# A change to a kernel

A Trainium2 kernel in raw Bass. Each change is traced through the code before it is run; then its result is given, and at the end why.

## The inputs

From the reference program:

~~~python
kernel_name = 'mk_hybrid_d1_jaxref_r8_b79f65'
~~~

The reference program's inputs, by name, type and shape:

~~~text
L0_attn_a_x: float32 [1, 2048, 128]
L0_attn_a_Wq: float32 [128, 128]
L0_attn_a_Wk: float32 [128, 128]
L0_attn_a_Wv: float32 [128, 128]
L0_attn_a_Wo: float32 [128, 128]
L0_attn_b_Wq: float32 [256, 128]
L0_attn_b_Wkv_down: float32 [64, 128]
L0_attn_b_Wk_up: float32 [256, 64]
L0_attn_b_Wv_up: float32 [256, 64]
L0_attn_b_Wo: float32 [128, 256]
L0_ffn_wi_w: float32 [512, 128]
L0_ffn_wo_w: float32 [128, 512]
L0_ffn_lora_As: float32 [8, 16, 128]
L0_ffn_lora_Bs: float32 [8, 512, 16]
L0_ffn_top_k_indices: int32 [2]
L0_ffn_top_k_values: float32 [2]
~~~

## The kernel

This version passes the check below. Lines that stand in the diff are not repeated here, as marked.

~~~python
import numpy as np
import concourse.bass as bass
from concourse import mybir
from contextlib import ExitStack
def build(nc, x_in, a_wqT, a_wkT, a_wv, a_woT, b_wqT, b_wdT, b_wkT, b_wvT, b_woT,
          wiT, woT, lora_a, lora_bT, top_idx, top_val, row_expert, out):
    f32, f16, i32 = mybir.dt.float32, mybir.dt.float16, mybir.dt.int32
    ALU, ACT, AX = mybir.AluOpType, mybir.ActivationFunctionType, mybir.AxisListType.X
    ds = bass.ds
    P = 128
    N, D = x_in.shape
    TT = N // P
    BK = 512
    TB = BK // P
    NB = TT // TB
    EPS = 1e-5
# ... lines 17 to 22 stand in the diff
    NCH = N // QC
    QT = QC // P
# ... lines 25 to 33 stand in the diff
    E2 = 2
    ER = lora_a.shape[0]
    ctx = ExitStack()
    with ctx:
        def sb(name, shape, dt=f32):
            return ctx.enter_context(nc.sbuf_tensor(name, shape, dt))
        def sem(name):
            return ctx.enter_context(nc.semaphore(name))
        x = sb("x", [P, TT, D])
        awq, awk, awv, awo = (sb(n, [P, D]) for n in ("awq", "awk", "awv", "awo"))
        bwq, bwd, bwk = sb("bwq", [P, H * HD]), sb("bwd", [P, LR]), sb("bwk", [LR, H * HD])
        bwv, bwo = sb("bwv", [LR, H * HD]), sb("bwo", [P, HG, D])
        wi, wo = sb("wi", [P, F]), sb("wo", [P, FT, D])
        la, lb = sb("la", [ER, D]), sb("lb", [ER, F])
        idx_i, rowx = sb("idx_i", [ER, E2], i32), sb("rowx", [ER, 1])
        tv = sb("tv", [P, E2])
        ident, zero16 = sb("ident", [P, P]), sb("zero16", [P, BK], f16)
        ones = sb("ones", [P, HD])
        idx_f, pick = sb("idx_f", [ER, E2]), sb("pick", [ER, E2])
        lbx = sb("lbx", [ER, E2, F])
# ... lines 54 to 59 stand in the diff
        cmat, t1, zs = sb("cmat", [P, D]), sb("t1", [P, D]), sb("zs", [P, D])
        zmax, zsum, zrec = sb("zmax", [P, 1]), sb("zsum", [P, 1]), sb("zrec", [P, 1])
        ze, zn = sb("ze", [P, D]), sb("zn", [P, D])
        ntm, mix = sb("ntm", [P, D]), sb("mix", [P, D])
        r0, r1 = sb("r0", [P, 2, BK]), sb("r1", [P, 2, BK])
# ... lines 65 to 123 stand in the diff
            for b in range(NB):
                sp.wait_ge(s_xf, NB + b + 2)
                sp.dma_start(nat(out)[:, b * TB:(b + 1) * TB, :], x[:, b * TB:(b + 1) * TB, :]).then_inc(s_out, 16)
            sp.wait_ge(s_out, 16 * NB)
        @block.gpsimd
        def _(gp):
            gp.memset(ident[:, :], 0.0).then_inc(s_gp, 1)
            gp.wait_ge(s_gp, 1)
            gp.affine_select(out=ident[:, :], in_=ident[:, :], compare_op=ALU.not_equal, fill=1.0,
                             base=0, pattern=[[-1, P]], channel_multiplier=1).then_inc(s_const, 1)
            gp.memset(ones[:, :], 1.0).then_inc(s_const, 1)
            gp.memset(zero16[:, :], 0.0).then_inc(s_const, 1)
            gp.wait_ge(s_const, 3)
            gp.memset(Ks[SK:SR, :, :], 1.0).then_inc(s_ones, 1)
            gp.wait_ge(s_ones, 1)
            gp.wait_ge(s_az, 3)
            blocks = zs[:, :].rearrange("p (b j) -> p b j", j=AD)
            gp.affine_select(out=blocks, in_=blocks, compare_op=ALU.is_ge, fill=-1e30, base=0,
                             pattern=[[-AD, A_HEADS], [0, AD]], channel_multiplier=1).then_inc(s_gp, 1)
# ... lines 143 to 158 stand in the diff
        def _(act):
            for dst, src in ((la, lora_a), (lb, lora_bT), (wi, wiT)):
                act.dma_start(dst[:, :], src).then_inc(s_wf, 16)
            act.dma_start(wo[:, :, :], woT.rearrange("(t p) d -> p t d", p=P)).then_inc(s_wf, 16)
            act.dma_start(rowx[:, :], row_expert).then_inc(s_wf, 16)
            act.dma_start(idx_i[:, :], top_idx.partition_broadcast(ER)).then_inc(s_wf, 16)
            act.dma_start(tv[:, :], top_val.partition_broadcast(P)).then_inc(s_wf, 16)
# ... lines 166 to 190 stand in the diff
            for n in range(2 * HG * NB):
                act.wait_ge(s_qk, n + 1)
                act.copy(high[:, n // NB, (n % NB) * BK:(n % NB + 1) * BK], ps[:, n % 4, :]).then_inc(s_hi, 1)
            for n in range(KB // 2):
# ... lines 195 to 220 stand in the diff
            chain = [0]
            def link(ins):
# ... lines 223 to 284 stand in the diff
            dve.wait_ge(s_ze, 1)
# ... lines 286 to 392 stand in the diff
                for t in range(b * TB, (b + 1) * TB):
                    last = mm(ps[:, b, (t % TB) * P:(t % TB + 1) * P], hT[:, t * P:(t + 1) * P], mix[:, :],
# ... lines 395 to 401 stand in the diff
            pe.wait_ge(s_xf, NB + 1)
            transposed(2)
            pe.wait_ge(s_hT, 3 * NB)
            pe.wait_ge(s_wb, 16 * 5)
            for b in range(NB):
# ... lines 407 to 414 stand in the diff
                   start=True, stop=True).then_inc(s_qk, 1)
            for n in range(KB // 2):
                if n >= 4:
                    pe.wait_ge(s_vc, n - 3)
                for k in range(2):
                    kb = 2 * n + k
                    last = mm(ps[:, 4 + n % 4, k * H * HD:(k + 1) * H * HD], latT[:, kb * P:(kb + 1) * P], bwv[:, :],
                              start=True, stop=True)
# ... lines 423 to 518 stand in the diff
    import concourse.bacc as bacc
    from concourse.bass_utils import run_bass_kernel_spmd
    a = {k: np.asarray(v) for k, v in inputs.items()}
    T = lambda v: np.ascontiguousarray(v.T)
    x = a["L0_attn_a_x"]
    experts, rank, d = a["L0_ffn_lora_As"].shape
    f = a["L0_ffn_lora_Bs"].shape[1]
    arrays = {
        "x_in": np.ascontiguousarray(x.reshape(-1, d)),
        "a_wqT": T(a["L0_attn_a_Wq"]), "a_wkT": T(a["L0_attn_a_Wk"]),
        "a_wv": np.ascontiguousarray(a["L0_attn_a_Wv"]), "a_woT": T(a["L0_attn_a_Wo"]),
        "b_wqT": T(a["L0_attn_b_Wq"]), "b_wdT": T(a["L0_attn_b_Wkv_down"]),
        "b_wkT": T(a["L0_attn_b_Wk_up"]), "b_wvT": T(a["L0_attn_b_Wv_up"]), "b_woT": T(a["L0_attn_b_Wo"]),
        "wiT": T(a["L0_ffn_wi_w"]), "woT": T(a["L0_ffn_wo_w"]),
        "lora_a": np.ascontiguousarray(a["L0_ffn_lora_As"].reshape(experts * rank, d)),
        "lora_bT": np.ascontiguousarray(a["L0_ffn_lora_Bs"].transpose(0, 2, 1).reshape(experts * rank, f)),
        "top_idx": np.ascontiguousarray(a["L0_ffn_top_k_indices"]),
        "top_val": np.ascontiguousarray(a["L0_ffn_top_k_values"]),
        "row_expert": np.repeat(np.arange(experts, dtype=np.float32), rank)[:, None],
    }
    nc = bacc.Bacc("TRN2", target_bir_lowering=False, num_devices=1)
    aps = [nc.dram_tensor(k, v.shape, mybir.dt.from_np(v.dtype), kind="ExternalInput").ap() for k, v in arrays.items()]
    out = nc.dram_tensor("out", arrays["x_in"].shape, mybir.dt.float32, kind="ExternalOutput").ap()
    build(nc, *aps, out)
    r = run_bass_kernel_spmd(nc, [arrays], core_ids=[0])
    return r.results[0]["out"].reshape(x.shape)
~~~

## The check

Each version is built for the chip and then run in the instruction-level simulator with its race detector on. The run must end, and the outputs must be finite and agree with the reference within bounds. A version can fail by a data race, a semaphore race, a deadlock, NaN or inf, wrong values, a read of memory that it has not written, or a refusal by the build. The simulator fills memory that was never written with NaN and refuses most reads of bytes that still belong to an earlier tile. The race detector takes semaphore waits and drains, with what follows from them, as order. Queue order serves between TensorE's matmuls and transposes, except in the row-tile case below; on another engine it does not order a compute instruction's write after an earlier compute instruction's read, whatever the distance. It also counts as data races, when nothing orders them, two engines on one PSUM bank and 32-partition quadrant, reads included; two matmuls from different row tiles of one tiling mode into one bank and quadrant; and two Pool instructions in which different Q7 cores both read or both write the same 16 partitions, the cores being counted from each operand's start partition. A wait on an engine's compute instruction covers its earlier compute instructions. Most reads of SBUF or PSUM bytes last written under another tensor's name are refused, padding included.

## Change 1, to the kernel above

~~~diff
--- before.py
+++ after.py
@@ -17,6 +17,7 @@
     A_HEADS = 16
     AD = D // A_HEADS
     H, HD, LR = 8, 32, b_wdT.shape[1]
+    HPG = 4
     HG = 2
     SCALE = float(HD) ** -0.5
     QC = 256
@@ -25,9 +26,10 @@
     KB = N // P
     KP = KB // 2
     SK = 3 * HD
-    MROW = 16 * 2 * QT
+    MROW = 16 * 2
     SR = SK + 2
     U = 8
+    SUM_SLOT = 5
     NM, NE = 2, 4
     F = wiT.shape[1]
     FT = F // P
@@ -54,6 +56,7 @@
         weff = sb("weff", [P, E2, F])
         stats, mean = sb("stats", [P, TT, 6]), sb("mean", [P, TT])
         std, rstd = sb("std", [P, TT]), sb("rstd", [P, TT])
+        diff, shift = sb("diff", [P, TT]), sb("shift", [P, TT])
         wide = sb("wide", [P, 2, N])
         h = wide[:, 0, :].rearrange("p (t d) -> p t d", d=D)
         hT = wide[:, 1, :]
@@ -65,59 +68,66 @@
         r = sb("r", [P, FT, BK])
         latT = sb("latT", [LR, N])
         high, low = sb("high", [P, 2 * HG, N], f16), sb("low", [P, 2 * HG, N], f16)
-        Qs, Ks = sb("Qs", [P, H, N], f16), sb("Ks", [P, H, N], f16)
+        Qs, Ks = sb("Qs", [P, NCH, H, QC], f16), sb("Ks", [P, H, N], f16)
         V = sb("V", [P, KB, H * HD])
         vst = sb("vst", [P, HG, 2, P])
         prob = high[:, :, :].bitcast(f32).rearrange("p s (h q) -> p (s h) q", q=QC).rearrange("p (k h) q -> p k h q", k=2)
         pair = low[:, 0:2, :].bitcast(f32).rearrange("p s (h q) -> p (s h) q", q=QC)
         mpart, mcol = sb("mpart", [P, H, U]), sb("mcol", [P, H * QT])
         mh, ml = sb("mh", [H * QT, P], f16), sb("ml", [H * QT, P], f16)
-        oraw, osum = sb("oraw", [P, BK]), sb("osum", [P, BK])
+        oraw, osum, orec = sb("oraw", [P, BK]), sb("osum", [P, BK]), sb("orec", [P, BK])
         oT = wide
         ps = ctx.enter_context(nc.psum_tensor("ps", [P, 8, BK], f32))
         MB0, EB0, OB, SB = 0, NM, NM + NE, NM + NE + 1
-        s_x, s_wa, s_wf, s_wb, s_out = (sem(n) for n in ("s_x", "s_wa", "s_wf", "s_wb", "s_out"))
-        s_gp, s_dv, s_ac = sem("s_gp"), sem("s_dv"), sem("s_ac")
+        HB0, YB = 4, 0
+        s_in = [sem(f"s_in{b}") for b in range(NB)]
+        s_wa, s_wf, s_wb, s_out = (sem(n) for n in ("s_wa", "s_wf", "s_wb", "s_out"))
+        s_gp, s_dv, s_shift = sem("s_gp"), sem("s_dv"), sem("s_shift")
         s_const, s_pick, s_weffp, s_weff = sem("s_const"), sem("s_pick"), sem("s_weffp"), sem("s_weff")
-        NLN = 4
         s_st, s_ve = sem("s_st"), sem("s_ve")
         s_std, s_h, s_tr, s_hT = sem("s_std"), sem("s_h"), sem("s_tr"), sem("s_hT")
         s_ap, s_az, s_am = sem("s_ap"), sem("s_az"), sem("s_am")
         s_ze, s_mask = sem("s_ze"), sem("s_mask")
         s_mixp, s_x1 = sem("s_mixp"), sem("s_x1")
-        s_hid, s_r0, s_r1, s_r, s_y, s_xf = (sem(n) for n in ("s_hid", "s_r0", "s_r1", "s_r", "s_y", "s_xf"))
+        s_hid, s_r0, s_r1, s_r, s_dn, s_xf = (sem(n) for n in ("s_hid", "s_r0", "s_r1", "s_r", "s_dn", "s_xf"))
         s_lat, s_latc, s_qk, s_hi, s_lo, s_vp, s_vc = (sem(n) for n in ("s_lat", "s_latc", "s_qk", "s_hi", "s_lo", "s_vp", "s_vc"))
-        s_stack, s_ones = sem("s_stack"), sem("s_ones")
+        s_stack, s_lows, s_ones = [sem(f"s_stack{g}") for g in range(HG)], sem("s_lows"), sem("s_ones")
         s_sm, s_maxed, s_mcol, s_mT, s_mneg, s_mrow = (sem(n) for n in ("s_sm", "s_maxed", "s_mcol", "s_mT", "s_mneg", "s_mrow"))
         s_se, s_p, s_pv, s_pair, s_sum, s_vst = (sem(n) for n in ("s_se", "s_p", "s_pv", "s_pair", "s_sum", "s_vst"))
-        s_acc, s_evac, s_oT = sem("s_acc"), sem("s_evac"), sem("s_oT")
+        s_evac, s_orec, s_oT = sem("s_evac"), sem("s_orec"), sem("s_oT")
+        s_norm = sem("s_norm")
         s_wop, s_x3 = sem("s_wop"), sem("s_x3")
         block = ctx.enter_context(nc.Block())
+        K_HIGH, K_LOW, Q_HIGH, Q_LOW = (0, 2), 1, (0, 1), 2
+        def stack_of(n, row, hd):
+            rows = slice(row * HD, (row + 1) * HD)
+            return Qs[rows, :, hd, :] if n else Ks[rows, hd, :]
         nat = lambda t: t.rearrange("(t p) d -> p t d", p=P)
         @block.sync
         def _(sp):
             for b in range(NB):
-                sp.dma_start(x[:, b * TB:(b + 1) * TB, :], nat(x_in)[:, b * TB:(b + 1) * TB, :]).then_inc(s_x, 16)
+                sp.dma_start(x[:, b * TB:(b + 1) * TB, :], nat(x_in)[:, b * TB:(b + 1) * TB, :]).then_inc(s_in[b], 16)
             for dst, src in ((awk, a_wkT), (awq, a_wqT), (awv, a_wv), (awo, a_woT)):
                 sp.dma_start(dst[:, :], src).then_inc(s_wa, 16)
             for dst, src in ((bwq, b_wqT), (bwd, b_wdT), (bwk, b_wkT), (bwv, b_wvT)):
                 sp.dma_start(dst[:, :], src).then_inc(s_wb, 16)
             sp.dma_start(bwo[:, :, :], b_woT.rearrange("(g p) d -> p g d", p=P)).then_inc(s_wb, 16)
-            for n, (stack, parts) in enumerate(((Ks, (high, low, high)), (Qs, (high, high, low)))):
-                for g in range(HG):
-                    slot = n * HG + g
+            for g in range(HG):
+                for n, (stack, rows) in enumerate(((Ks, K_HIGH), (Qs, Q_HIGH))):
+                    slot = 2 * g + n
                     sp.wait_ge(s_hi, NB * (slot + 1))
-                    sp.wait_ge(s_lo, NB * (slot + 1))
-                    for hh in range(H // HG):
-                        for row, part in enumerate(parts):
-                            sp.dma_start(stack[row * HD:(row + 1) * HD, g * 4 + hh, :],
-                                         part[hh * HD:(hh + 1) * HD, slot, :]).then_inc(s_stack, 16)
+                    for hh in range(HPG):
+                        for row in rows:
+                            dst = stack_of(n, row, HPG * g + hh)
+                            src = high[hh * HD:(hh + 1) * HD, slot, :]
+                            if n:
+                                src = src.rearrange("r (c q) -> r c q", q=QC)
+                            sp.dma_start(dst, src).then_inc(s_stack[g], 16)
             def max_rows(chunk):
                 sp.wait_ge(s_mneg, 2 * chunk + 2)
                 for row, part in ((SK, mh), (SK + 1, ml)):
-                    for t in range(QT):
-                        sp.dma_start(Qs[row:row + 1, :, ds(chunk * QC + t * P, P)],
-                                     part[t * H:(t + 1) * H, :]).then_inc(s_mrow, 16)
+                    dst = Qs[row:row + 1, ds(chunk, 1), :, :].rearrange("o c h q -> o (c h q)")
+                    sp.dma_start(dst, part[:, :]).then_inc(s_mrow, 16)
             max_rows(0)
             with sp.Fori(0, NCH - 1) as c:
                 max_rows(c + 1)
@@ -143,16 +153,15 @@
             gp.wait_ge(s_gp, 2)
             gp.affine_select(out=blocks, in_=blocks, compare_op=ALU.is_ge, fill=-1e30, base=AD - 1,
                              pattern=[[AD, A_HEADS], [0, AD]], channel_multiplier=-1).then_inc(s_mask, 1)
-            gp.wait_ge(s_stack, 16 * 2 * H * 3)
+            gp.wait_ge(s_lows, 2 * HG)
             gp.sem_inc(s_pair, HG)
-            G4 = 4
             with gp.Fori(0, NCH) as c:
                 with gp.Fori(0, KP) as p:
                     n = c * KP + p
                     for g in range(HG):
                         gp.wait_ge(s_p, n * U + (NE + 4 * g + 4))
                         gp.wait_ge(s_sum, n * HG + (g + 1))
-                        hs = slice(g * G4, (g + 1) * G4)
+                        hs = slice(g * HPG, (g + 1) * HPG)
                         gp.tensor_tensor(pair[:, hs, :], prob[:, 0, hs, :], prob[:, 1, hs, :],
                                          ALU.add).then_inc(s_pair, 1)
         @block.scalar
@@ -166,25 +175,26 @@
             def ln(k):
                 act.wait_ge(s_ve, k + 1)
                 act.activation(std[:, :], std[:, :], ACT.Sqrt).then_inc(s_std, 1)
-            def transposed(k):
-                for b in range(0, NB, 2):
+                act.wait_ge(s_shift, k + 1)
+                for t in range(TT // 2, TT):
+                    act.activation(h[:, t, :], x[:, t, :], ACT.Identity, bias=shift[:, t:t + 1],
+                                   scale=rstd[:, t:t + 1]).then_inc(s_norm, 1)
+                for b in range(NB // 2, NB):
                     act.wait_ge(s_tr, NB * k + b + 1)
+                    act.wait_ge(s_hT, NB * k + b)
                     act.copy(hT[:, b * BK:(b + 1) * BK], ps[:, b, :]).then_inc(s_hT, 1)
             def ffn(k):
                 with act.Fori(0, NB) as c:
                     for ft in range(FT):
                         act.wait_ge(s_hid, c * FT + (k * NB * FT + ft + 1))
                         act.wait_ge(s_r, c * FT + (k * NB * FT + ft + 1))
-                        act.activation(r0[:, ft % 2, :], ps[:, 2 * (ft % 2), :], ACT.Relu).then_inc(s_r0, 1)
+                        act.activation(r0[:, ft % 2, :], ps[:, HB0 + 2 * (ft % 2), :], ACT.Relu).then_inc(s_r0, 1)
             ln(0)
-            transposed(0)
             act.wait_ge(s_am, 1)
             act.activation(ze[:, :], zs[:, :], ACT.Exp, bias=zmax[:, :], accum_out=zsum[:, :]).then_inc(s_ze, 1)
             ln(1)
-            transposed(1)
             ffn(0)
             ln(2)
-            transposed(2)
             for b in range(NB):
                 act.wait_ge(s_lat, b + 1)
                 act.copy(latT[:, b * BK:(b + 1) * BK], ps[0:LR, 4 + b, :]).then_inc(s_latc, 1)
@@ -195,26 +205,37 @@
                 act.wait_ge(s_vp, n + 1)
                 act.copy(V[:, 2 * n:2 * n + 2, :].rearrange("p a b -> p (a b)"), ps[:, 4 + n % 4, :]).then_inc(s_vc, 1)
             act.sem_inc(s_p, NE)
-            with act.Fori(0, NCH) as c:
-                with act.Fori(0, KP) as p:
-                    n = c * KP + p
-                    for u in range(U):
-                        g, k, hp = u // 4, (u // 2) % 2, u % 2
-                        if u % 4 == 0:
-                            act.wait_ge(s_pair, n * HG + (g + 1))
-                        if u % 2 == 0:
-                            act.wait_ge(s_pv, n * 4 + (2 * g + k + 1))
-                        if u % 4 == 2:
-                            act.copy(vst[:, g, :, :], V[:, ds(p * 2, 2), g * P:(g + 1) * P]).then_inc(s_vst, 1)
-                        act.wait_ge(s_se, n * U + (u + 1))
-                        hs = slice(4 * g + 2 * hp, 4 * g + 2 * hp + 2)
-                        act.activation(prob[:, k, hs, :].rearrange("p a b -> p (a b)"), ps[:, EB0 + u % NE, :],
-                                       ACT.Exp, scale=SCALE).then_inc(s_p, 1)
-                act.wait_ge(s_acc, c + 1)
-                act.wait_ge(s_oT, c * HG + HG)
+            act.preload_act_table(ACT.Exp)
+            def exponentials(chunk, p, between=None):
+                n = chunk * KP + p
+                for u in range(U):
+                    g, k, hp = u // 4, (u // 2) % 2, u % 2
+                    if u % 4 == 0:
+                        act.wait_ge(s_pair, n * HG + (g + 1))
+                    if u % 2 == 0:
+                        act.wait_ge(s_pv, n * 4 + (2 * g + k + 1))
+                    if u % 4 == 2:
+                        act.copy(vst[:, g, :, :], V[:, ds(p * 2, 2), g * P:(g + 1) * P]).then_inc(s_vst, 1)
+                    act.wait_ge(s_se, n * U + (u + 1))
+                    hs = slice(HPG * g + 2 * hp, HPG * g + 2 * hp + 2)
+                    act.activation(prob[:, k, hs, :].rearrange("p a b -> p (a b)"), ps[:, EB0 + u % NE, :],
+                                   ACT.Exp, scale=SCALE).then_inc(s_p, 1)
+                    if between and u == SUM_SLOT:
+                        between()
+            def evacuate(chunk):
+                act.wait_ge(s_sum, chunk * HG * KP + (HG * KP + HG))
+                act.wait_ge(s_oT, chunk * HG + HG)
+                act.copy(osum[:, :], ps[:, SB, :]).then_inc(s_evac, 1)
                 act.copy(oraw[:, :], ps[:, OB, :]).then_inc(s_evac, 1)
+            exponentials(0, 0)
+            with act.Fori(0, NCH - 1) as c:
+                with act.Fori(1, KP) as p:
+                    exponentials(c, p)
+                exponentials(c + 1, 0, lambda: evacuate(c))
+            with act.Fori(1, KP) as p:
+                exponentials(NCH - 1, p)
+            evacuate(NCH - 1)
             ln(3)
-            transposed(3)
             ffn(1)
         @block.vector
         def _(dve):
@@ -223,62 +244,75 @@
                 chain[0] += 1
                 ins.then_inc(s_dv, 1)
                 dve.wait_ge(s_dv, chain[0])
+            def statistics(b):
+                for j in range(TB):
+                    t = ds(b * TB + j, 1)
+                    dve.bn_stats(stats[:, t, :], x[:, t, :]).then_inc(s_st, 1)
             def ln(k):
-                UN = 4
-                with dve.Fori(0, TT // UN) as q:
-                    for j in range(UN):
-                        dve.bn_stats(stats[:, ds(q * UN + j, 1), :], x[:, ds(q * UN + j, 1), :]).then_inc(s_st, 1)
                 dve.wait_ge(s_st, TT * (k + 1))
                 even, odd = stats[:, :, 1], stats[:, :, 4]
-                link(dve.tensor_tensor(mean[:, :], even, odd, ALU.add))
-                link(dve.tensor_tensor(std[:, :], even, odd, ALU.subtract))
-                link(dve.tensor_tensor(std[:, :], std[:, :], std[:, :], ALU.mult))
-                link(dve.scalar_tensor_tensor(std[:, :], std[:, :], D / 4.0, stats[:, :, 2], ALU.mult, ALU.add))
-                link(dve.tensor_tensor(std[:, :], std[:, :], stats[:, :, 5], ALU.add))
-                link(dve.tensor_scalar(mean[:, :], mean[:, :], 0.5, None, ALU.mult))
+                dve.tensor_tensor(mean[:, :], even, odd, ALU.add).then_inc(s_dv, 1)
+                dve.tensor_tensor(std[:, :], stats[:, :, 2], stats[:, :, 5], ALU.add).then_inc(s_dv, 1)
+                chain[0] += 2
+                link(dve.tensor_tensor(diff[:, :], even, odd, ALU.subtract))
+                dve.tensor_scalar(mean[:, :], mean[:, :], 0.5, None, ALU.mult).then_inc(s_dv, 1)
+                chain[0] += 1
+                link(dve.tensor_tensor(diff[:, :], diff[:, :], diff[:, :], ALU.mult))
+                link(dve.scalar_tensor_tensor(std[:, :], diff[:, :], D / 4.0, std[:, :], ALU.mult, ALU.add))
                 dve.tensor_scalar(std[:, :], std[:, :], 1.0 / D, EPS, ALU.mult, ALU.add).then_inc(s_ve, 1)
                 dve.wait_ge(s_std, k + 1)
                 link(dve.reciprocal(rstd[:, :], std[:, :]))
-                with dve.Fori(0, TT // UN) as q:
-                    for j in range(UN):
-                        t = ds(q * UN + j, 1)
-                        dve.tensor_scalar(h[:, t, :], x[:, t, :], mean[:, t], rstd[:, t],
-                                          ALU.subtract, ALU.mult).then_inc(s_h, 1)
-            def transposed(k):
-                for b in range(1, NB, 2):
+                dve.scalar_tensor_tensor(shift[:, :], mean[:, :], -1.0, rstd[:, :], ALU.mult, ALU.mult).then_inc(s_shift, 1)
+                for t in range(TT // 2):
+                    dve.tensor_scalar(h[:, t, :], x[:, t, :], mean[:, t:t + 1], rstd[:, t:t + 1],
+                                      ALU.subtract, ALU.mult).then_inc(s_h, 1)
+                for b in range(NB // 2):
                     dve.wait_ge(s_tr, NB * k + b + 1)
                     dve.tensor_copy(hT[:, b * BK:(b + 1) * BK], ps[:, b, :]).then_inc(s_hT, 1)
             def ffn(k):
-                with dve.Fori(0, NB) as c:
-                    for ft in range(FT):
-                        n = c * FT + (k * NB * FT + ft)
-                        dve.wait_ge(s_hid, n + 1)
-                        dve.tensor_scalar(r1[:, ft % 2, :], ps[:, 2 * (ft % 2) + 1, :], 0.0, tv[:, 1:2],
-                                          ALU.max, ALU.mult).then_inc(s_r1, 1)
-                        dve.wait_ge(s_r1, n + 1)
-                        dve.wait_ge(s_r0, n + 1)
-                        dve.wait_ge(s_y, c + (k * NB + 1))
-                        dve.scalar_tensor_tensor(r[:, ft, :], r0[:, ft % 2, :], tv[:, 0:1], r1[:, ft % 2, :],
-                                                 ALU.mult, ALU.add).then_inc(s_r, 1)
-                    dve.wait_ge(s_y, c + (k * NB + 2))
+                def mix_experts(c, ft):
+                    n = c * FT + (k * NB * FT + ft)
+                    dve.wait_ge(s_hid, n + 1)
+                    dve.tensor_scalar(r1[:, ft % 2, :], ps[:, HB0 + 2 * (ft % 2) + 1, :], 0.0, tv[:, 1:2],
+                                      ALU.max, ALU.mult).then_inc(s_r1, 1)
+                    dve.wait_ge(s_r1, n + 1)
+                    dve.wait_ge(s_r0, n + 1)
+                    dve.wait_ge(s_dn, n + 1)
+                    dve.scalar_tensor_tensor(r[:, ft, :], r0[:, ft % 2, :], tv[:, 0:1], r1[:, ft % 2, :],
+                                             ALU.mult, ALU.add).then_inc(s_r, 1)
+                def add_result(c):
+                    dve.wait_ge(s_dn, c * FT + (k * NB * FT + 2 * FT))
                     xs = x[:, ds(c * TB, TB), :].rearrange("p a b -> p (a b)")
-                    dve.tensor_tensor(xs, ps[:, 4, :], xs, ALU.add).then_inc(s_xf, 1)
+                    dve.tensor_tensor(xs, ps[:, YB, :], xs, ALU.add).then_inc(s_xf, 1)
+                    if k == 0:
+                        dve.wait_ge(s_xf, c + 2)
+                        statistics(c)
+                mix_experts(0, 0)
+                with dve.Fori(0, NB - 1) as c:
+                    for ft in range(1, FT):
+                        mix_experts(c, ft)
+                    mix_experts(c + 1, 0)
+                    add_result(c)
+                for ft in range(1, FT):
+                    mix_experts(NB - 1, ft)
+                add_result(NB - 1)
+            for b in range(NB):
+                dve.wait_ge(s_in[b], 16)
+                statistics(b)
+            ln(0)
             dve.wait_ge(s_wf, 16 * 7)
             link(dve.tensor_copy(idx_f[:, :], idx_i[:, :]))
             link(dve.tensor_scalar(pick[:, :], idx_f[:, :], rowx[:, 0:1], None, ALU.is_equal))
             for e in range(E2):
                 dve.tensor_scalar(lbx[:, e, :], lb[:, :], pick[:, e:e + 1], None, ALU.mult).then_inc(s_pick, 1)
-            for e in range(E2):
-                dve.wait_ge(s_weffp, e + 1)
-                dve.tensor_tensor(weff[:, e, :], ps[:, 6 + e, :], wi[:, :], ALU.add).then_inc(s_weff, 1)
-            dve.wait_ge(s_x, 16 * NB)
-            ln(0)
-            transposed(0)
             for n, dst in enumerate((cmat, t1)):
                 dve.wait_ge(s_ap, n + 1)
                 dve.tensor_copy(dst[:, :], ps[:, 4 + n, 0:D]).then_inc(s_az, 1)
             dve.wait_ge(s_ap, 3)
-            dve.tensor_scalar(zs[:, :], ps[:, 6, 0:D], float(AD) ** -0.5, None, ALU.mult).then_inc(s_az, 1)
+            dve.tensor_scalar(zs[:, :], ps[:, 4, 0:D], float(AD) ** -0.5, None, ALU.mult).then_inc(s_az, 1)
+            for e in range(E2):
+                dve.wait_ge(s_weffp, e + 1)
+                dve.tensor_tensor(weff[:, e, :], ps[:, 6 + e, :], wi[:, :], ALU.add).then_inc(s_weff, 1)
             dve.wait_ge(s_mask, 1)
             link(dve.reduce_max(zrec[:, :], zs[:, :], axis=AX))
             dve.tensor_scalar(zmax[:, :], zrec[:, :], -1.0, None, ALU.mult).then_inc(s_am, 1)
@@ -286,107 +320,162 @@
             dve.wait_ge(s_am, 1)
             link(dve.reciprocal(zrec[:, :], zsum[:, :]))
             dve.tensor_scalar(zn[:, :], ze[:, :], zrec[:, 0:1], None, ALU.mult).then_inc(s_az, 1)
-            for n, dst in enumerate((ntm, mix)):
+            for n, (dst, bank) in enumerate(((ntm, 5), (mix, 4))):
                 dve.wait_ge(s_ap, n + 4)
-                dve.tensor_copy(dst[:, :], ps[:, 4 + n, 0:D]).then_inc(s_az, 1)
+                dve.tensor_copy(dst[:, :], ps[:, bank, 0:D]).then_inc(s_az, 1)
             for b in range(NB):
                 dve.wait_ge(s_mixp, b + 1)
                 xs = x[:, b * TB:(b + 1) * TB, :].rearrange("p a b -> p (a b)")
                 dve.tensor_tensor(xs, ps[:, b, :], xs, ALU.add).then_inc(s_x1, 1)
-            dve.wait_ge(s_x1, NB)
+                dve.wait_ge(s_x1, b + 1)
+                statistics(b)
             dve.sem_inc(s_r, 2)
             ln(1)
-            transposed(1)
             ffn(0)
-            dve.wait_ge(s_xf, NB + 1)
             ln(2)
-            transposed(2)
             for n in range(2 * HG * NB):
                 cols = slice((n % NB) * BK, (n % NB + 1) * BK)
                 dve.wait_ge(s_hi, n + 1)
                 dve.tensor_tensor(low[:, n // NB, cols], ps[:, n % 4, :], high[:, n // NB, cols],
                                   ALU.subtract).then_inc(s_lo, 1)
+                if n % NB == NB - 1:
+                    slot = n // NB
+                    g, of_q = slot // 2, slot % 2
+                    dve.wait_ge(s_lo, n + 1)
+                    for hh in range(HPG):
+                        dst = stack_of(of_q, Q_LOW if of_q else K_LOW, HPG * g + hh)
+                        src = low[hh * HD:(hh + 1) * HD, slot, :]
+                        if of_q:
+                            src = src.rearrange("r (c q) -> r c q", q=QC)
+                        last = dve.tensor_copy(dst, src)
+                    last.then_inc(s_lows, 1)
             dve.sem_inc(s_maxed, NM)
             dve.sem_inc(s_oT, HG)
-            def maxima(chunk):
-                with dve.Fori(0, H) as hd:
-                    for u in range(U):
-                        dve.wait_ge(s_sm, chunk * H * U + (hd * U + (u + 1)))
-                        dve.reduce_max(mpart[:, ds(hd, 1), u:u + 1], ps[:, MB0 + u % NM, :], axis=AX).then_inc(s_maxed, 1)
+            def maxima(chunk, hd, units=range(U)):
+                for u in units:
+                    dve.wait_ge(s_sm, chunk * H * U + (hd * U + (u + 1)))
+                    dve.reduce_max(mpart[:, ds(hd, 1), u:u + 1], ps[:, MB0 + u % NM, :], axis=AX).then_inc(s_maxed, 1)
+            def columns(chunk):
                 dve.wait_ge(s_maxed, chunk * H * U + (H * U + NM))
-                dve.reduce_max(mcol[:, :].rearrange("p (t h) -> p t h", t=QT),
-                               mpart[:, :, :].rearrange("p h (t j) -> p t h j", t=QT),
+                dve.reduce_max(mcol[:, :], mpart[:, :, :].rearrange("p h (t j) -> p (h t) j", t=QT),
                                axis=AX).then_inc(s_mcol, 1)
+                dve.wait_ge(s_mcol, chunk + 1)
+            def split(chunk):
                 dve.wait_ge(s_mT, chunk + 1)
                 dve.wait_ge(s_mrow, chunk * MROW)
                 mT = ps[0:H * QT, MB0, 0:P]
                 dve.tensor_scalar(mh[:, :], mT, -1.0, None, ALU.mult).then_inc(s_mneg, 1)
                 dve.wait_ge(s_mneg, chunk * 2 + 1)
                 dve.scalar_tensor_tensor(ml[:, :], mT, -1.0, mh[:, :], ALU.mult, ALU.subtract).then_inc(s_mneg, 1)
-            def evacuate(chunk):
-                dve.wait_ge(s_acc, chunk + 1)
-                dve.wait_ge(s_oT, chunk * HG + HG)
-                dve.reciprocal(osum[:, :], ps[:, SB, :]).then_inc(s_evac, 1)
+            RP = BK // U
+            def reciprocals(chunk, piece):
+                dve.wait_ge(s_evac, chunk * 2 + 3)
+                dve.reciprocal(orec[:, ds(piece * RP, RP)], osum[:, ds(piece * RP, RP)]).then_inc(s_orec, 1)
+            def normalise(chunk):
                 dve.wait_ge(s_evac, chunk * 2 + 4)
+                dve.wait_ge(s_orec, chunk * U + U)
                 for g in range(HG):
                     dve.tensor_tensor(oT[:, g, ds(chunk * QC, QC)], oraw[:, g * QC:(g + 1) * QC],
-                                      osum[:, g * QC:(g + 1) * QC], ALU.mult).then_inc(s_oT, 1)
-            maxima(0)
-            with dve.Fori(0, NCH - 1) as c:
-                maxima(c + 1)
-                evacuate(c)
-            evacuate(NCH - 1)
+                                      orec[:, g * QC:(g + 1) * QC], ALU.mult).then_inc(s_oT, 1)
+            def with_maxima(c, of_last):
+                with dve.Fori(2, H) as hd:
+                    maxima(c + 1, hd)
+                    if of_last:
+                        reciprocals(c - 1, hd - 2)
+                columns(c + 1)
+                maxima(c + 2, 0, range(0, 2))
+                split(c + 1)
+                maxima(c + 2, 0, range(2, U))
+                if of_last:
+                    reciprocals(c - 1, H - 2)
+                    reciprocals(c - 1, H - 1)
+                    normalise(c - 1)
+                maxima(c + 2, 1)
+            with dve.Fori(0, H) as hd:
+                maxima(0, hd)
+            columns(0)
+            maxima(1, 0, range(0, 2))
+            split(0)
+            maxima(1, 0, range(2, U))
+            maxima(1, 1)
+            with_maxima(0, False)
+            with dve.Fori(1, NCH - 1) as c:
+                with_maxima(c, True)
+            for chunk in (NCH - 2, NCH - 1):
+                for piece in range(U):
+                    reciprocals(chunk, piece)
+                normalise(chunk)
             for b in range(NB):
                 dve.wait_ge(s_wop, b + 1)
                 xs = x[:, b * TB:(b + 1) * TB, :].rearrange("p a b -> p (a b)")
                 dve.tensor_tensor(xs, ps[:, b, :], xs, ALU.add).then_inc(s_x3, 1)
-            dve.wait_ge(s_x3, NB)
+                dve.wait_ge(s_x3, b + 1)
+                statistics(b)
             ln(3)
-            transposed(3)
             ffn(1)
         @block.tensor
         def _(pe):
             mm = pe.matmul
-            def transposed(k):
+            def transposed(k, then=None):
                 for b in range(NB):
-                    pe.wait_ge(s_h, TT * k + (b + 1) * TB)
+                    half = NB // 2
+                    if b < half:
+                        pe.wait_ge(s_h, TT // 2 * k + (b + 1) * TB)
+                    else:
+                        pe.wait_ge(s_norm, TT // 2 * k + (b - half + 1) * TB)
                     for t in range(TB):
                         last = pe.transpose(ps[:, b, t * P:(t + 1) * P], h[:, b * TB + t, :], ident[:, :])
                     last.then_inc(s_tr, 1)
+                    if then:
+                        then(b)
             def ffn(k):
-                pe.wait_ge(s_hT, NB * (k * 2 + 2))
-                with pe.Fori(0, NB) as c:
-                    for ft in range(FT):
-                        pe.wait_ge(s_r, c * FT + (k * NB * FT + ft + 1))
-                        for e in range(E2):
-                            last = mm(ps[:, 2 * (ft % 2) + e, :], weff[:, e, ft * P:(ft + 1) * P],
-                                      hT[:, ds(c * BK, BK)], start=True, stop=True)
-                        last.then_inc(s_hid, 1)
-                    pe.wait_ge(s_r, c * FT + (k * NB * FT + FT + 2))
-                    pe.wait_ge(s_xf, c + (k * NB + 1))
+                def hidden(c, ft):
+                    pe.wait_ge(s_hT, c + (k * 2 * NB + NB + 1))
+                    pe.wait_ge(s_r, c * FT + (k * NB * FT + ft + 1))
+                    for e in range(E2):
+                        last = mm(ps[:, HB0 + 2 * (ft % 2) + e, :], weff[:, e, ft * P:(ft + 1) * P],
+                                  hT[:, ds(c * BK, BK)], start=True, stop=True)
+                    last.then_inc(s_hid, 1)
+                def down(c, ft):
+                    pe.wait_ge(s_r, c * FT + (k * NB * FT + ft + 3))
+                    if ft == 0:
+                        pe.wait_ge(s_xf, c + (k * NB + 1))
                     for t in range(TB):
-                        for ft in range(FT):
-                            last = mm(ps[:, 4, t * P:(t + 1) * P], r[:, ft, t * P:(t + 1) * P], wo[:, ft, :],
-                                      start=(ft == 0), stop=(ft == FT - 1))
-                    last.then_inc(s_y, 1)
+                        last = mm(ps[:, YB, t * P:(t + 1) * P], r[:, ft, t * P:(t + 1) * P], wo[:, ft, :],
+                                  start=(ft == 0 and t == 0), stop=(ft == FT - 1), skip_group_check=True)
+                    last.then_inc(s_dn, 1)
+                def chunk(c, more):
+                    for ft in range(1, FT):
+                        hidden(c, ft)
+                        down(c, ft - 1)
+                    if more:
+                        hidden(c + 1, 0)
+                    down(c, FT - 1)
+                hidden(0, 0)
+                with pe.Fori(0, NB - 1) as c:
+                    chunk(c, True)
+                chunk(NB - 1, False)
             pe.wait_ge(s_const, 3)
-            for e in range(E2):
+            def lora(e):
                 pe.wait_ge(s_pick, e + 1)
                 mm(ps[:, 6 + e, :], la[:, :], lbx[:, e, :], start=True, stop=True).then_inc(s_weffp, 1)
-            transposed(0)
+            def gram(b):
+                for t in range(b * TB, (b + 1) * TB):
+                    last = mm(ps[:, 4, 0:D], h[:, t, :], h[:, t, :], start=(t == 0), stop=(t == TT - 1))
+                if b == NB - 1:
+                    last.then_inc(s_ap, 1)
+            transposed(0, gram)
             pe.wait_ge(s_wa, 64)
-            for t in range(TT):
-                last = mm(ps[:, 4, 0:D], h[:, t, :], h[:, t, :], start=(t == 0), stop=(t == TT - 1))
-            last.then_inc(s_ap, 1)
             pe.wait_ge(s_az, 1)
             mm(ps[:, 5, 0:D], cmat[:, :], awk[:, :], start=True, stop=True).then_inc(s_ap, 1)
+            lora(0)
             pe.wait_ge(s_az, 2)
-            pe.wait_ge(s_weff, E2)
-            mm(ps[:, 6, 0:D], t1[:, :], awq[:, :], start=True, stop=True).then_inc(s_ap, 1)
+            mm(ps[:, 4, 0:D], t1[:, :], awq[:, :], start=True, stop=True).then_inc(s_ap, 1)
+            lora(1)
             pe.wait_ge(s_az, 4)
-            mm(ps[:, 4, 0:D], zn[:, :], awv[:, :], start=True, stop=True).then_inc(s_ap, 1)
+            mm(ps[:, 5, 0:D], zn[:, :], awv[:, :], start=True, stop=True).then_inc(s_ap, 1)
             pe.wait_ge(s_az, 5)
-            mm(ps[:, 5, 0:D], ntm[:, :], awo[:, :], start=True, stop=True).then_inc(s_ap, 1)
+            mm(ps[:, 4, 0:D], ntm[:, :], awo[:, :], start=True, stop=True).then_inc(s_ap, 1)
             pe.wait_ge(s_az, 6)
             pe.wait_ge(s_hT, NB)
             for b in range(NB):
@@ -395,7 +484,8 @@
                               start=True, stop=True)
                 last.then_inc(s_mixp, 1)
             pe.wait_ge(s_x1, NB)
-            pe.sem_inc(s_y, 1)
+            pe.sem_inc(s_dn, FT)
+            pe.wait_ge(s_weff, E2)
             pe.sem_inc(s_xf, 1)
             transposed(1)
             ffn(0)
@@ -407,8 +497,9 @@
                 mm(ps[0:LR, 4 + b, :], bwd[:, :], hT[:, b * BK:(b + 1) * BK], start=True, stop=True).then_inc(s_lat, 1)
             pe.wait_ge(s_latc, NB)
             for n in range(2 * HG * NB):
-                g, b = (n // NB) % HG, n % NB
-                w, rhs = (bwk, latT) if n < HG * NB else (bwq, hT)
+                slot, b = n // NB, n % NB
+                g, of_q = slot // 2, slot % 2
+                w, rhs = (bwq, hT) if of_q else (bwk, latT)
                 if n >= 4:
                     pe.wait_ge(s_lo, n - 3)
                 mm(ps[:, n % 4, :], w[:, g * P:(g + 1) * P], rhs[:, b * BK:(b + 1) * BK],
@@ -423,96 +514,115 @@
                 last.then_inc(s_vp, 1)
             pe.wait_ge(s_vc, KB // 2)
             pe.wait_ge(s_lo, 2 * HG * NB)
-            pe.wait_ge(s_ones, 1)
-            pe.wait_ge(s_stack, 16 * 2 * H * 3)
             pe.sem_inc(s_pv, 4)
             pe.sem_inc(s_sum, HG)
-            pe.sem_inc(s_evac, 0 + 2)
+            pe.sem_inc(s_evac, 2)
             def score_max(chunk, hd, u):
                 t, j = u // 4, u % 4
                 pe.wait_ge(s_maxed, chunk * H * U + (hd * U + (u + 1)))
-                mm(ps[:, MB0 + u % NM, :], Qs[0:SK, ds(hd, 1), ds(chunk * QC + t * P, P)],
+                at = chunk if isinstance(chunk, int) else chunk % NCH
+                mm(ps[:, MB0 + u % NM, :], Qs[0:SK, ds(at, 1), ds(hd, 1), t * P:(t + 1) * P],
                    Ks[0:SK, ds(hd, 1), j * BK:(j + 1) * BK], start=True, stop=True).then_inc(s_sm, 1)
             def max_transpose(chunk):
                 pe.wait_ge(s_mcol, chunk + 1)
+                pe.wait_ge(s_maxed, chunk * H * U + (H * U + NM + 1))
                 pe.transpose(ps[0:H * QT, MB0, 0:P], mcol[:, :], ident[:, :]).then_inc(s_mT, 1)
             def score_exp(chunk, p, u):
                 g, k, hp = u // 4, (u // 2) % 2, u % 2
                 pe.wait_ge(s_p, (chunk * KP + p) * U + (u + 1))
                 for a in range(2):
-                    hd = 4 * g + 2 * hp + a
+                    hd = HPG * g + 2 * hp + a
                     last = mm(ps[:, EB0 + u % NE, a * QC:(a + 1) * QC], Ks[0:SR, hd, ds(p * 2 * P + k * P, P)],
-                              Qs[0:SR, hd, ds(chunk * QC, QC)], start=True, stop=True)
+                              Qs[0:SR, ds(chunk, 1), hd, :], start=True, stop=True)
                 last.then_inc(s_se, 1)
             def weigh(n, g, k):
                 if k == 0:
                     pe.wait_ge(s_vst, n * HG + (g + 1))
                 pe.wait_ge(s_p, n * U + (NE + 4 * g + 2 * k + 2))
-                for j in range(4):
+                for j in range(HPG):
                     last = mm(ps[j * HD:(j + 1) * HD, OB, g * QC:(g + 1) * QC], vst[:, g, k, j * HD:(j + 1) * HD],
-                              prob[:, k, 4 * g + j, :], start=False, stop=True, skip_group_check=True)
+                              prob[:, k, HPG * g + j, :], start=False, stop=True, skip_group_check=True)
                 last.then_inc(s_pv, 1)
             def total(n, g):
                 pe.wait_ge(s_pair, n * HG + (HG + g + 1))
-                for j in range(4):
-                    last = mm(ps[j * HD:(j + 1) * HD, SB, g * QC:(g + 1) * QC], ones[:, :], pair[:, 4 * g + j, :],
+                for j in range(HPG):
+                    last = mm(ps[j * HD:(j + 1) * HD, SB, g * QC:(g + 1) * QC], ones[:, :], pair[:, HPG * g + j, :],
                               start=False, stop=True, skip_group_check=True)
                 last.then_inc(s_sum, 1)
-            def attend(c, with_max):
-                pe.wait_ge(s_evac, c * 2 + 2)
+            def clear(chunk):
+                pe.wait_ge(s_evac, chunk * 2 + 2)
                 for bank in (OB, SB):
                     mm(ps[:, bank, :], zero16[:, 0:P], zero16[:, :], start=True, stop=True)
-                pe.wait_ge(s_mrow, c * MROW + MROW)
-                def iteration(p, first):
-                    n = c * KP + p
+            def first(chunk, head_of, rest):
+                n = chunk * KP
+                pe.wait_ge(s_mrow, chunk * MROW + MROW)
+                for u in range(U):
+                    score_max(*head_of, u)
+                    score_exp(chunk, 0, u)
+                    if rest and u == 1:
+                        weigh(n - 1, 1, 1)
+                    if rest and u == 2:
+                        total(n - 1, 0)
+                    if rest and u == SUM_SLOT:
+                        total(n - 1, 1)
+                clear(chunk)
+                for g, k in ((0, 0), (0, 1), (1, 0)):
+                    weigh(n, g, k)
+            def pair_of_blocks(chunk, p, head_of=None, transpose=False):
+                n = chunk * KP + p
+                units = list(range(U))
+                for u in range(U):
+                    if transpose and u == 2:
+                        max_transpose(chunk + 1)
+                    elif head_of:
+                        if transpose and u == 3:
+                            pe.wait_ge(s_mneg, chunk * 2 + 4)
+                        score_max(*head_of, units.pop(0))
+                    score_exp(chunk, p, u)
+                    if u == 1:
+                        weigh(n - 1, 1, 1)
+                    if u == 2:
+                        total(n - 1, 0)
+                    if u == 3:
+                        weigh(n, 0, 0)
+                    if u == 5:
+                        weigh(n, 0, 1)
+                    if u == 6:
+                        total(n - 1, 1)
+                    if u == 7:
+                        weigh(n, 1, 0)
+                    if transpose and u == 6:
+                        score_max(*head_of, units.pop(0))
+            for g in range(HG):
+                pe.wait_ge(s_stack[g], 16 * 4 * HPG)
+                pe.wait_ge(s_lows, 2 * (g + 1))
+                with pe.Fori(g * HPG, (g + 1) * HPG) as hd:
                     for u in range(U):
-                        if with_max:
-                            score_max(c + 1, p, u)
-                        score_exp(c, p, u)
-                        if u == 1 and not first:
-                            weigh(n - 1, 1, 1)
-                        if u == 2 and not first:
-                            total(n - 1, 0)
-                        if u == 3:
-                            weigh(n, 0, 0)
-                        if u == 5:
-                            weigh(n, 0, 1)
-                        if u == 6 and not first:
-                            total(n - 1, 1)
-                        if u == 7:
-                            weigh(n, 1, 0)
-                iteration(0, True)
-                with pe.Fori(1, KP) as p:
-                    iteration(p, False)
-                n = c * KP + (KP - 1)
-                weigh(n, 1, 1)
-                total(n, 0)
-                pe.wait_ge(s_pair, n * HG + (HG + 2))
-                for j in range(4):
-                    last = mm(ps[j * HD:(j + 1) * HD, SB, QC:2 * QC], ones[:, :], pair[:, 4 + j, :],
-                              start=False, stop=True, skip_group_check=True)
-                last.then_inc(s_sum, 1)
-            def finish_chunk():
-                mm(ps[:, SB, 0:2], zero16[:, 0:P], zero16[:, 0:2], start=False, stop=True,
-                   skip_group_check=True).then_inc(s_acc, 1)
-            with pe.Fori(0, H) as hd:
-                for u in range(U):
-                    score_max(0, hd, u)
-            max_transpose(0)
+                        score_max(0, hd, u)
+            for u in range(U):
+                if u == 2:
+                    max_transpose(0)
+                    pe.wait_ge(s_mneg, 2)
+                score_max(1, 0, u)
+            first(0, (1, 1), False)
             with pe.Fori(0, NCH - 1) as c:
-                attend(c, True)
-                finish_chunk()
-                max_transpose(c + 1)
-            attend(NCH - 1, False)
-            finish_chunk()
-            pe.wait_ge(s_oT, HG * (NCH + 1))
-            for b in range(NB):
+                with pe.Fori(1, KP - 1) as p:
+                    pair_of_blocks(c, p, (c + 1, p + 1))
+                pair_of_blocks(c, KP - 1, (c + 2, 0), True)
+                first(c + 1, (c + 2, 1), True)
+            with pe.Fori(1, KP) as p:
+                pair_of_blocks(NCH - 1, p)
+            n = NCH * KP
+            weigh(n - 1, 1, 1)
+            total(n - 1, 0)
+            total(n - 1, 1)
+            for b in range(NB):
+                pe.wait_ge(s_oT, HG * ((b + 1) * BK // QC + 1))
                 for t in range(b * TB, (b + 1) * TB):
                     for g in range(HG):
                         last = mm(ps[:, b, (t % TB) * P:(t % TB + 1) * P], oT[:, g, t * P:(t + 1) * P], bwo[:, g, :],
                                   start=(g == 0), stop=(g == HG - 1))
                 last.then_inc(s_wop, 1)
-            pe.wait_ge(s_x3, NB)
             transposed(3)
             ffn(1)
 def kernel(**inputs):
~~~

### Trace

1. Hunks in order.
 - Constants: `HPG`, `MROW` 64→32, `SUM_SLOT`.
 - Buffers: `diff`, `shift` and `orec` are new; `Qs` becomes [P, NCH, H, QC].
 - Semaphores: `s_in[b]`, `s_shift`, `s_norm`, `s_lows`, `s_stack[g]`, `s_dn` and `s_orec`; `s_acc` and `s_y` go.
 - SP: stack DMAs for the high parts only; max rows as one DMA per part.
 - Pool: waits `s_lows` instead of `s_stack`.
 - ACT: half of the normalisation and transposed copies, and evacuation inside the exponentials.
 - DVE: statistics moved, ffn pipelined, low parts copied into the stacks, maxima run ahead, reciprocals in pieces.
 - PE: gram interleaved, ffn pipelined, maxima further ahead, the output projection started per block.

2. Sizes. `j = u % 4` over `BK` columns of Ks gives N = 2048: NB = 4, TT = 16, NCH = 8, KP = 8, QT = 2. With `NM, NE = 2, 4`, maxima use banks 0–1, exponentials 2–5, OB is 6 and SB is 7.

3. LayerNorm. Could `mean` or `rstd` be overwritten while still read? The DVE reads of `mean` end in `s_h`, PE waits for it, and DVE waits `s_tr`. ACT reads `shift` and `rstd` before `s_norm`; PE waits for that before `s_tr`, and later PE products (`s_mixp`, `s_hid`) and ACT's copies (`s_hi`) return the order to DVE. `std` is written before the linked `diff` operation, so its update has a wait. Closed.

4. FFN. `hidden` waits `s_r >= n+1` (seed 2), so the results using its bank pair two steps back are done. `down` waits n+3, which is result n. `add_result(c)` waits `s_dn >= (c+2)*FT` (seed FT), so all of chunk c's downs are done. `r` slot 0 for c+1 waits `s_dn >= (c+1)*FT+1`, the old slot's reader. Bank 0 opens with one `start` at ft = 0, t = 0; the other columns find cleared bits and overwrite, as the Trainium skill's PSUM page states. Its transposed copy is behind `s_hT >= 5`. Closed.

5. Stacks. PE waits four high copies per head of each group (two for K, two for Q: 64·HPG = 256) and `s_lows`. The low copies start at quadrant boundaries. The wait on `s_ones` is gone, so who orders `Ks[SK:SR]`? Pool waits `s_ones` before `s_mask`, and DVE waits `s_mask` long before `s_lows`. Closed. `prob` aliases `high`, whose DMA readers PE waits for before any `s_se`. Closed.

6. Max rows. `mcol` is ordered (h t), so `mh` row h·2+t flattens to h·256+t·128+q, which matches the Qs row (h q). `split(c)` waits `s_mrow >= 32c` before it overwrites `mh`, so later DMAs cannot fill an earlier wait. The lengths agree: 16·128 = 2048.

7. Transposes of maxima. In `pair_of_blocks(c, 7, (c+2, 0), True)`, units 0 and 1 go to banks 0 and 1. The transpose waits `s_maxed >= (c+1)*64+67` (seed 2), so unit 0 has been reduced. DVE reduces units 0 and 1, then runs `split`. PE waits `s_mneg >= 2c+4` before unit 2 returns to bank 0. The pops run 0, 1, 2, 3, 4, then 5 and 6 at u = 6, and 7. `mpart` is rewritten only after `s_mcol`. No cycle.

8. Evacuation. For c = 1, `total(7, 1)` brings `s_sum` to 18, which is what `evacuate(0)` waits for, placed after exponential 5. `clear(1)` waits `s_evac >= 4`, both copies. `reciprocals(c)` follows the osum copy of c, and ACT made that copy after `s_oT >= 2c+2`, so the old reads of `orec` by `normalise(c-1)` are ordered too. Closed.

9. The output projection. Formerly `pe.wait_ge(s_oT, HG * (NCH + 1))` stood before all of it. Now `pe.wait_ge(s_oT, HG * ((b + 1) * BK // QC + 1))` asks for 6, 10, 14 and 18 at b = 0..3. As data these suffice: the seed 2 plus chunks 0–1 gives 6. Do they also free banks 0–3?

10. Banks 2 and 3 are freed by the last `weigh`, which waits for all of ACT's exponentials. For banks 0 and 1 the last users are the extra look-ahead maxima. At c = 6, `first(7, (8, 1), True)` issues `score_max(8, 1, u)`, with `at` = 0. Unit 6 is in bank 0 and unit 7 in bank 1. DVE reads them in the final `maxima(c + 2, 1)` of `with_maxima(6, True)`.

11. What does PE wait on afterwards? Unit 7 waits `s_maxed` only to the reduction of unit 5. `pair_of_blocks(7, p)` has no head and so no `s_maxed` wait. Its other waits are `s_p`, `s_vst` and `s_pair`.

12. Could these bring DVE's last reductions in indirectly? ACT's latest wait on DVE before its last exponential is in `evacuate(6)`, for `s_oT >= 14`. That is `normalise(5)`, which stands before `maxima(8, 1)` in `with_maxima(6)`. Pool waits `s_p` and `s_sum`, from ACT and PE. `clear(7)` rests on `evacuate(6)`. `s_mrow >= 256` rests on `split(7)`, also earlier. None covers the reductions of units 6 and 7.

13. At b = 0, PE then writes `ps[:, 0, ...]` after `s_oT >= 6`, reached by `normalise(1)` in `with_maxima(2)`. DVE's read of bank 0 for (8,1,6) has no ordered path before it. At b = 1, `s_oT >= 10` is `normalise(3)`, and the read of bank 1 for (8,1,7) is likewise open. Only 16 or more would cover them, because `normalise(6)` follows `maxima(8, 1)`. The PSUM page says that a matmul write and a VectorE read of one bank and quadrant need semaphore order, and seven iterations of distance are not such an order.

14. The rest. Bank 2 at b = 2 and bank 3 at b = 3 are covered by step 10. `transposed(3)` follows `s_h` and `s_norm`, both after every `s_x3`, so dropping PE's `s_x3` wait is harmless. `h` is rewritten over `oT` only after DVE has seen `s_wop` 4.

15. Weighing. Counts, values and progress hold by hand. One fault stands: the write to bank 0 at b = 0 against the look-ahead reduction of (8,1,6), repeated in bank 1 at b = 1. In time DVE is probably long done, so values should be right; a detector that takes only the waited values as order should report it. Some doubt remains if it credits increments beyond the awaited value. The forecast is a data race.

Verdict before the run: it fails with a data race (chance of passing: 30 in 100).

### Result

The version failed with a data race.

~~~text
PsumBankConflict: PSUM bank conflict (core 0): PE WRITE(ps) and the earlier DVE READ(ps) both use PSUM bank 0, partitions 0-31, and nothing orders them: the earlier instruction is DVE instruction #803 and engine PE is only synchronized with DVE instructions through #802.
Prior Instruction I-1499 : DVE TensorReduce wait:S[s_sm]>=R[DVE_tmp_1496] out=[dt.float32@mpart_set+14:[[64, 128], [1, 1]]] in=[dt.float32@ps_set:[[4096, 128], [1, 512]]] op=AluOpType.max axis=AxisListType.X  update:S[s_maxed]++1
Current Instruction I-3198 :  PE Matmult wait:S[s_oT]>=6 out=[dt.float32@ps_set:[[4096, 128], [1, 128]]] in=[dt.float32@bwo_set:[[256, 128], [1, 128]], dt.float32@wide_set:[[4096, 128], [1, 128]]] start_tensor_calc=True stop_tensor_calc=False tile_size=(128, 128) tile_position=(0, 0) 
  Fi
~~~

## Trying a fix

Steps 10 to 13 found this: DVE #803, writing `mpart` at +14 (head 1, unit 6), is bank 0's last look-ahead read, and PE's `s_oT` wait of 6 leaves #802 as the limit. The repair needs all 528 reductions plus `NM`, an `s_maxed` wait of 530, covering bank 1 too.

~~~diff
--- before.py
+++ after.py
@@ -617,4 +617,5 @@
             total(n - 1, 0)
             total(n - 1, 1)
+            pe.wait_ge(s_maxed, NCH * H * U + 2 * U + NM)
             for b in range(NB):
                 pe.wait_ge(s_oT, HG * ((b + 1) * BK // QC + 1))
~~~

The count is 8·64 reductions, 16 look-ahead ones and the seed 2: exactly 530, reached and never passed. DVE needs nothing that PE issues later to get there, so no cycle arises, and the projection still starts block by block. A miscount would deadlock. A second fault could show in `ffn(1)` or the last LayerNorm, which the first run did not finish, but their waits mirror parts that already ran. Chance of passing: 90 in 100.

The patched version passed the check.

The run confirms that a wait for 530 orders the projection after the last reductions and causes no deadlock; the patched version was not run on a chip, and bank 1 was not tested alone. The patch cures the fault and keeps the blockwise `s_oT` waits. Blocks 0 to 2 still need not wait for `normalise(6)` or `normalise(7)`, which stand after the last reductions. Block 0 needs 529 and block 1 530, so waits inside the loop would also do. The sentence that a miscount would deadlock holds only for a count above 530: a wait for 529 would leave bank 1 open, and one for 528 both banks.

## Why change 1 failed

The deciding rule is the check's: semaphore order, per bank and quadrant. Before the change, `pe.wait_ge(s_oT, HG * (NCH + 1))` came after every reduction, and there was no chunk 8.

On a chip only two short reductions remain while PE passes seven block pairs paced by ACT, so overlap looks unlikely but nothing forbids it; not run.

The trace in hindsight. The forecast was right, and by the real cause. Steps 10 to 13 decided it, step 11 by finding how far PE's last `s_maxed` wait reaches. Step 13 has one false count: "Only 16 or more would cover them". `normalise(5)` leaves `s_oT` at 2 + 12 = 14 and the first increment of `normalise(6)` makes 15, so 15 already covers; the waits 6 and 10 still fall short. On step 15's doubt, that the detector might credit increments beyond the awaited value: in this run it credited none that would cover the read. Bank 1, the trace's second place, is not named by the message; the patched version covers it by the same wait.

To carry over. When producers run ahead past the last chunk, find which wait covers the consumer's reads of the surplus results before their banks or buffers are reused, especially where one final wait is split into smaller ones per block.
